# DLRM tower: id rows for the later one-hot steps broadcast by DMA from an int16 DRAM copy, with a shallower table staging ring

A Trainium2 kernel in raw Bass, reviewed for correctness before it was run.

## The reference

~~~python
import numpy as np
import jax
import jax.numpy as jnp
def _softmax(x, axis=-1):
    return jax.nn.softmax(x, axis=axis)
def _gelu(x):
    return jax.nn.gelu(x, approximate=True)
def _silu(x):
    return jax.nn.silu(x)
def _sigmoid(x):
    return jax.nn.sigmoid(x)
def _layernorm(x, axis=-1, eps=1e-05):
    m = jnp.mean(x, axis=axis, keepdims=True)
    v = jnp.var(x, axis=axis, keepdims=True)
    return (x - m) / jnp.sqrt(v + eps)
def _scatter_add(tgt, idx, src, axis=0):
    return tgt.at[idx].add(src)
def _segment_sum(src, seg, n):
    return jax.ops.segment_sum(src, seg, n)
kernel_name = 'mk_dlrm_tower_d1_rec_r8_6b3d88'
def setup_inputs(seed: int=0):
    np.random.seed(seed)
    _w = jnp.asarray
    def _rec_inputs():
        import jax
        import jax.numpy as jnp
        _tk = jax.random.key(seed)
        ids = jnp.stack([jax.random.randint(jax.random.fold_in(_tk, 200 + f), (512,), 0, v, jnp.int32) for f, v in enumerate([125000, 1000, 12500, 1250, 1250, 1000, 1000, 1000, 1250, 1250, 1250, 1000, 1000, 12500, 1000, 1000, 1250, 1250, 12500, 12500, 12500, 12500, 1000, 1000, 1000, 1000])], axis=1)
        tbl_0 = 0.05 * jax.random.normal(jax.random.fold_in(_tk, 500 + 0), (125000, 128), jnp.float32)
        tbl_1 = 0.05 * jax.random.normal(jax.random.fold_in(_tk, 500 + 1), (1000, 128), jnp.float32)
        tbl_2 = 0.05 * jax.random.normal(jax.random.fold_in(_tk, 500 + 2), (12500, 128), jnp.float32)
        tbl_3 = 0.05 * jax.random.normal(jax.random.fold_in(_tk, 500 + 3), (1250, 128), jnp.float32)
        tbl_4 = 0.05 * jax.random.normal(jax.random.fold_in(_tk, 500 + 4), (1250, 128), jnp.float32)
        tbl_5 = 0.05 * jax.random.normal(jax.random.fold_in(_tk, 500 + 5), (1000, 128), jnp.float32)
        tbl_6 = 0.05 * jax.random.normal(jax.random.fold_in(_tk, 500 + 6), (1000, 128), jnp.float32)
        tbl_7 = 0.05 * jax.random.normal(jax.random.fold_in(_tk, 500 + 7), (1000, 128), jnp.float32)
        tbl_8 = 0.05 * jax.random.normal(jax.random.fold_in(_tk, 500 + 8), (1250, 128), jnp.float32)
        tbl_9 = 0.05 * jax.random.normal(jax.random.fold_in(_tk, 500 + 9), (1250, 128), jnp.float32)
        tbl_10 = 0.05 * jax.random.normal(jax.random.fold_in(_tk, 500 + 10), (1250, 128), jnp.float32)
        tbl_11 = 0.05 * jax.random.normal(jax.random.fold_in(_tk, 500 + 11), (1000, 128), jnp.float32)
        tbl_12 = 0.05 * jax.random.normal(jax.random.fold_in(_tk, 500 + 12), (1000, 128), jnp.float32)
        tbl_13 = 0.05 * jax.random.normal(jax.random.fold_in(_tk, 500 + 13), (12500, 128), jnp.float32)
        tbl_14 = 0.05 * jax.random.normal(jax.random.fold_in(_tk, 500 + 14), (1000, 128), jnp.float32)
        tbl_15 = 0.05 * jax.random.normal(jax.random.fold_in(_tk, 500 + 15), (1000, 128), jnp.float32)
        tbl_16 = 0.05 * jax.random.normal(jax.random.fold_in(_tk, 500 + 16), (1250, 128), jnp.float32)
        tbl_17 = 0.05 * jax.random.normal(jax.random.fold_in(_tk, 500 + 17), (1250, 128), jnp.float32)
        tbl_18 = 0.05 * jax.random.normal(jax.random.fold_in(_tk, 500 + 18), (12500, 128), jnp.float32)
        tbl_19 = 0.05 * jax.random.normal(jax.random.fold_in(_tk, 500 + 19), (12500, 128), jnp.float32)
        tbl_20 = 0.05 * jax.random.normal(jax.random.fold_in(_tk, 500 + 20), (12500, 128), jnp.float32)
        tbl_21 = 0.05 * jax.random.normal(jax.random.fold_in(_tk, 500 + 21), (12500, 128), jnp.float32)
        tbl_22 = 0.05 * jax.random.normal(jax.random.fold_in(_tk, 500 + 22), (1000, 128), jnp.float32)
        tbl_23 = 0.05 * jax.random.normal(jax.random.fold_in(_tk, 500 + 23), (1000, 128), jnp.float32)
        tbl_24 = 0.05 * jax.random.normal(jax.random.fold_in(_tk, 500 + 24), (1000, 128), jnp.float32)
        tbl_25 = 0.05 * jax.random.normal(jax.random.fold_in(_tk, 500 + 25), (1000, 128), jnp.float32)
        _rk = jax.random.fold_in(_tk, 7)
        r_dense_features = 7.22013e-05 + 1.00017 * jax.random.normal(jax.random.fold_in(_rk, 101), (512, 128), jnp.float32)
        W_top1 = 0.0456912 * jax.random.normal(jax.random.fold_in(_tk, 801), (479, 512), jnp.float32)
        W_top2 = 0.0441942 * jax.random.normal(jax.random.fold_in(_tk, 802), (512, 256), jnp.float32)
        W_top3 = 0.0625 * jax.random.normal(jax.random.fold_in(_tk, 803), (256, 1), jnp.float32)
        b_top1 = jnp.zeros((512,), jnp.float32)
        b_top2 = jnp.zeros((256,), jnp.float32)
        return (r_dense_features, ids, tbl_0, tbl_1, tbl_2, tbl_3, tbl_4, tbl_5, tbl_6, tbl_7, tbl_8, tbl_9, tbl_10, tbl_11, tbl_12, tbl_13, tbl_14, tbl_15, tbl_16, tbl_17, tbl_18, tbl_19, tbl_20, tbl_21, tbl_22, tbl_23, tbl_24, tbl_25, W_top1, b_top1, W_top2, b_top2, W_top3)
    r_dense_features, ids, tbl_0, tbl_1, tbl_2, tbl_3, tbl_4, tbl_5, tbl_6, tbl_7, tbl_8, tbl_9, tbl_10, tbl_11, tbl_12, tbl_13, tbl_14, tbl_15, tbl_16, tbl_17, tbl_18, tbl_19, tbl_20, tbl_21, tbl_22, tbl_23, tbl_24, tbl_25, W_top1, b_top1, W_top2, b_top2, W_top3 = _rec_inputs()
    def _L0_rec_setup():
        import jax, jax.numpy as jnp
        import numpy as np
        FEATURE_NUM = 27
        key = jax.random.key(seed)
        k1, k2 = jax.random.split(key)
        B, N, D = (8192, FEATURE_NUM - 1, 128)
        dense_features = jax.random.normal(k1, (B, D), dtype=jnp.float32)
        sparse_features = jax.random.normal(k2, (B, N, D), dtype=jnp.float32)
        return {'dense_features': dense_features, 'sparse_features': sparse_features}
    _L0_rec_all = _L0_rec_setup()
    _L0_rec_in = {k: v for k, v in _L0_rec_all.items() if k in ()}
    del _L0_rec_all
    return {'r_dense_features': r_dense_features, 'ids': ids, 'tbl_0': tbl_0, 'tbl_1': tbl_1, 'tbl_2': tbl_2, 'tbl_3': tbl_3, 'tbl_4': tbl_4, 'tbl_5': tbl_5, 'tbl_6': tbl_6, 'tbl_7': tbl_7, 'tbl_8': tbl_8, 'tbl_9': tbl_9, 'tbl_10': tbl_10, 'tbl_11': tbl_11, 'tbl_12': tbl_12, 'tbl_13': tbl_13, 'tbl_14': tbl_14, 'tbl_15': tbl_15, 'tbl_16': tbl_16, 'tbl_17': tbl_17, 'tbl_18': tbl_18, 'tbl_19': tbl_19, 'tbl_20': tbl_20, 'tbl_21': tbl_21, 'tbl_22': tbl_22, 'tbl_23': tbl_23, 'tbl_24': tbl_24, 'tbl_25': tbl_25, 'W_top1': W_top1, 'b_top1': b_top1, 'W_top2': W_top2, 'b_top2': b_top2, 'W_top3': W_top3}
def reference(r_dense_features, ids, tbl_0, tbl_1, tbl_2, tbl_3, tbl_4, tbl_5, tbl_6, tbl_7, tbl_8, tbl_9, tbl_10, tbl_11, tbl_12, tbl_13, tbl_14, tbl_15, tbl_16, tbl_17, tbl_18, tbl_19, tbl_20, tbl_21, tbl_22, tbl_23, tbl_24, tbl_25, W_top1, b_top1, W_top2, b_top2, W_top3):
    import jax
    import jax.numpy as jnp
    def _L0_rec_ref(dense_features, sparse_features):
        import jax, jax.numpy as jnp
        import numpy as np
        FEATURE_NUM = 27
        combined = jnp.concatenate([dense_features[:, None, :], sparse_features], axis=1)
        interactions = jnp.einsum('bfd,bgd->bfg', combined, combined)
        iu, ju = jnp.triu_indices(FEATURE_NUM, k=1)
        return interactions[:, iu, ju]
    e = jnp.stack([tbl_0[ids[:, 0]], tbl_1[ids[:, 1]], tbl_2[ids[:, 2]], tbl_3[ids[:, 3]], tbl_4[ids[:, 4]], tbl_5[ids[:, 5]], tbl_6[ids[:, 6]], tbl_7[ids[:, 7]], tbl_8[ids[:, 8]], tbl_9[ids[:, 9]], tbl_10[ids[:, 10]], tbl_11[ids[:, 11]], tbl_12[ids[:, 12]], tbl_13[ids[:, 13]], tbl_14[ids[:, 14]], tbl_15[ids[:, 15]], tbl_16[ids[:, 16]], tbl_17[ids[:, 17]], tbl_18[ids[:, 18]], tbl_19[ids[:, 19]], tbl_20[ids[:, 20]], tbl_21[ids[:, 21]], tbl_22[ids[:, 22]], tbl_23[ids[:, 23]], tbl_24[ids[:, 24]], tbl_25[ids[:, 25]]], axis=1)
    z = _L0_rec_ref(r_dense_features, e)
    z = z.reshape(z.shape[0], -1)
    h = jnp.concatenate([z, r_dense_features], axis=1)
    h = jnp.maximum(h @ W_top1 + b_top1, 0.0)
    h = jnp.maximum(h @ W_top2 + b_top2, 0.0)
    y = h @ W_top3
    return y
_drawn_inputs = setup_inputs
def setup_inputs(seed=0):
    import zlib
    import numpy as np
    out = dict(_drawn_inputs(seed))
    spreads = {'b_top1': (0.0, 0.1), 'b_top2': (0.0, 0.1)}
    factors = {}
    for name, (base, spread) in spreads.items():
        noise = np.random.default_rng([zlib.crc32(name.encode()), seed]).standard_normal(out[name].shape)
        drawn = base * np.exp(spread * noise) if base else spread * noise
        out[name] = jnp.asarray(drawn.astype(out[name].dtype))
    for name, factor in factors.items():
        out[name] = (out[name] * factor).astype(out[name].dtype)
    return out
~~~

## The kernel before

This version passed the check below.

Parts that the change does not touch are left out, as marked.

~~~python
import concourse.bass as bass
from concourse import mybir
from contextlib import ExitStack
N_TABLES = 26
CHUNKS = 8
SELECTED = 12
def dlrm_tower_kernel(nc, ids, ids_rows, dense, sel_tables, tables, second, w1, w2, b2, w3, out):
    f32, f32r, i32 = mybir.dt.float32, mybir.dt.float32r, mybir.dt.int32
    ACT, ALU = mybir.ActivationFunctionType, mybir.AluOpType
    P = 128
    T = ids.shape[1]
    S = len(sel_tables)
    F = S + 1 + len(tables)
    M = len(tables)
    RP = sel_tables[0].shape[0] // CHUNKS
    R = F // 2
    Q = 4
    SLOT = 32
    SB = P // Q
    U = 4
    HB = SB // U
    NS = R + 1
    NK = -(-NS // Q)
    NG = -(-M // Q)
    H1, H2 = w1.shape[2], w2.shape[2]
    C1 = H1 // P
    HH, CH = H1 // 2, C1 // 2
    BP = T * P
    TB = 4
    HT = 4
    RB = 2
    GB = 3
    WS = 2
    WARM = 12
    WV = -(-(NK + 1) // WS)
    LEAD = RP - RP % 16
    table_parts = [slice(0, LEAD), slice(LEAD, RP)]
    steps = [(0,)] + [(1,)] * (1 - S % 2) + [(i, i + 1) for i in range(2 - S % 2, S, 2)]
    NSTEP = len(steps)
    last_single = 1 - S % 2
    def step_of(i):
        return [n for n in range(NSTEP) if i in steps[n]][0]
    def group(q):
        return range(Q * q, min(Q * q + Q, M))
# ... lines 45 to 47 left out
    AFTER = [max(0, min(n - 1, NG)) for n in range(NSTEP + 1)]
# ... lines 49 to 52 left out
    def turns_after(n):
        return turns[AFTER[n]:AFTER[n + 1]]
    bank_of = [4 + n % 2 if n < AFTER[-1] else 3 + (n - AFTER[-1] + 1) % 3 for n in range(len(turns))]
    def user_before(n):
        return max([m for m in range(n) if bank_of[m] == bank_of[n]], default=None)
    def by_act(n):
        return n < AFTER[-1] or (turns[n][-1] is not None and turns[n][1] % 2 == 0)
    def act_turns(n):
        return len([m for m in range(n) if by_act(m)])
    def dve_turns(n):
        return n - act_turns(n)
    def loads(i):
        return sum(len(table_parts) if n < S else 1 for n in range(i % TB, i + 1, TB))
    def piece(i):
        return slice(WS * (i - S), min(WS * (i - S + 1), NK + 1))
    def by_dve(n, c):
        return (CHUNKS - 1) * n + c + 1
    def used(n, c):
        return CHUNKS * n + c + 1
    with ExitStack() as ctx:
        def sb(name, shape, dt=f32):
            return ctx.enter_context(nc.sbuf_tensor(name, shape, dt))
        def sem(name):
            return ctx.enter_context(nc.semaphore(name))
        ids_sb = sb("ids_sb", [P, T, M], i32)
        ids_i = sb("ids_i", [S, BP], i32)
        ids_f = sb("ids_f", [S, BP], f32r)
        ident = sb("ident", [P, P])
        ident_r = sb("ident_r", [S, S], f32r)
        rows = sb("rows", [P, RB, M, P])
        feats = sb("feats", [P, T, SB, Q, SLOT])
        ids_bc = [sb(f"ids_bc{i}", [P, 2, BP]) for i in range(2)]
        tab_hi = [sb(f"tab_hi{i}", [P, CHUNKS, P], f32r) for i in range(HT)]
        tab_lo = [sb(f"tab_lo{i}", [P, CHUNKS, P], f32r) for i in range(HT)]
        onehots = sb("onehots", [P, CHUNKS, 2, BP], f32r)
        stage = [sb(f"stage{i}", [P, CHUNKS * P]) for i in range(TB)]
        distance = sb("distance", [P, 2, BP])
        row_of_i = sb("row_of_i", [RP, CHUNKS], i32)
        row_of = sb("row_of", [RP, CHUNKS])
        dense_sb = sb("dense_sb", [P, T, P])
        dense_hi = sb("dense_hi", [P, T, P], f32r)
        dense_lo = sb("dense_lo", [P, T, P], f32r)
        picked = [sb(f"picked{i}", [P, NK, Q, SB]) for i in range(2)]
        sampled = [ids_bc[i][:, 0, :].rearrange("p (k n) -> p k n", k=NK) for i in range(2)]
        pairs_hi = [sb(f"pairs_hi{i}", [P, NK, P], f32r) for i in range(2)]
        pairs_lo = [sb(f"pairs_lo{i}", [P, NK, P], f32r) for i in range(2)]
        spare = onehots[:].rearrange("p c e n -> p (c e n)")[:, 0:2 * (NK + 1) * H1]
        w1_hi, w1_lo = (spare.rearrange("p (v k n) -> p v k n", v=2, n=H1)[:, v] for v in (0, 1))
# ... lines 101 to 116 left out
        banks = ctx.enter_context(nc.psum_tensor("banks", [P, 8, H1], f32))
# ... lines 118 to 120 left out
            return banks[:, 2 * (n % 2) + k, :]
        def spread_bank(n):
            return 7 if n == 1 and len(steps[n]) == 1 else 6
        def tr_ps(n):
            return banks[:, bank_of[n], :].rearrange("p (c n) -> p c n", n=P)
        def gram_ps(u):
            return banks[:, u % GB, 0:HB * SLOT].rearrange("p (i g) -> p i g", g=SLOT)
        def l1_half(e):
            return l1_ps[:, 0:HH] if e == 0 else banks[:, 1, 0:HH]
        def tab_part(i, part):
            return (tab_lo if part else tab_hi)[i % HT][0:RP, :, :]
        def onehot(n, c):
            at = slice(0, 2) if len(steps[n]) == 2 else slice(n, n + 1)
            return onehots[0:RP, c, at, :]
        def ids_of(n):
            return ids_bc[n % 2][:, 0:len(steps[n]), :]
        ids_loaded = sem("ids_loaded")
        ids_rows_loaded = sem("ids_rows_loaded")
        ids_float = sem("ids_float")
        ident_r_ready = sem("ident_r_ready")
        ids_spread = sem("ids_spread")
        ids_copied = sem("ids_copied")
        small_loaded = sem("small_loaded")
        dense_loaded = sem("dense_loaded")
        second_loaded = sem("second_loaded")
        stage_loaded = [sem(f"stage_loaded{i}") for i in range(TB)]
        gathered = [[sem(f"gathered{t}_{q}") for q in range(NG)] for t in range(T)]
        half_loaded = sem("half_loaded")
        half_hi_ready = sem("half_hi_ready")
        row_numbers = sem("row_numbers")
        hi_ready = sem("hi_ready")
        lo_ready = sem("lo_ready")
        onehot_by_dve = sem("onehot_by_dve")
        distance_ready = sem("distance_ready")
        onehot_by_act = sem("onehot_by_act")
        onehot_used = sem("onehot_used")
        selected_copied = sem("selected_copied")
        zeroed = sem("zeroed")
# ... lines 159 to 185 left out
        def turn_views(t, q):
            w = len(group(q))
            src = tr_ps(turns.index((t, q)))[:, 0:w, :].rearrange("p f n -> p n f")
            dst = feats[:, t, :, :, S + 1 + Q * q:S + 1 + Q * q + w].rearrange("p i s f -> p (i s) f")
# ... lines 190 to 198 left out
        def _(sp):
            sp.dma_start(ids_sb[:], ids).then_inc(ids_loaded, 16)
            sp.dma_start(ids_i[:], ids_rows).then_inc(ids_rows_loaded, 16)
            for i in range(S + WV + 1):
                if i >= TB:
                    sp.wait_ge(lo_ready, i - TB + 1)
                if i < S:
                    src = sel_tables[i].rearrange("(p c) d -> p (c d)", c=CHUNKS)
                    if i == 0:
                        half_row = CHUNKS * P // 2
                        for part in table_parts:
                            sp.dma_start(stage[0][part, 0:half_row], src[part, 0:half_row]).then_inc(half_loaded, 16)
                        for part in table_parts:
                            sp.dma_start(stage[0][part, half_row:], src[part, half_row:]).then_inc(stage_loaded[0], 16)
                    else:
                        for part in table_parts:
                            sp.dma_start(stage[i % TB][part, :], src[part, :]).then_inc(stage_loaded[i % TB], 16)
                else:
                    src = w1[:, piece(i), :] if i < S + WV else w2
                    src = src.rearrange("p c n -> p (c n)")
                    sp.dma_start(stage[i % TB][:, 0:src.shape[1]], src).then_inc(stage_loaded[i % TB], 16)
                if i == 2:
                    sp.dma_start(dense_sb[:].rearrange("d t p -> d (t p)"), dense).then_inc(dense_loaded, 16)
                    sp.dma_start(second_sb[:], second).then_inc(second_loaded, 16)
            sp.dma_start(b2_sb[:], b2[0, :].partition_broadcast(2)).then_inc(small_loaded, 16)
            sp.dma_start(w3_bc[:], w3[0, :].partition_broadcast(P)).then_inc(small_loaded, 16)
            sp.wait_ge(y_rows_ready, 1)
            sp.dma_start(out.rearrange("p t -> t p"), y_rows).then_inc(stored, 16)
            sp.wait_ge(stored, 16)
        @block.gpsimd
        def _(pool):
            nc.gpsimd.memset(ident[:], 0.0).then_inc(zeroed, 1)
            pool.wait_ge(zeroed, 1)
            nc.gpsimd.affine_select(out=ident[:], in_=ident[:], compare_op=ALU.not_equal, fill=1.0, base=0,
                                    pattern=[[-1, P]], channel_multiplier=1).then_inc(ident_ready, 1)
            nc.gpsimd.iota(row_of_i[:], pattern=[[1, CHUNKS]], base=0, channel_multiplier=CHUNKS).then_inc(
                row_numbers, 1)
            pool.wait_ge(ids_loaded, 16)
            for t in range(T):
                for m in range(M):
                    if t >= RB and m % Q == 0:
                        pool.wait_ge(transposed, turns.index((t - RB, m // Q)) + 1)
                    nc.gpsimd.indirect_dma_start(
                        out=rows[:, t % RB, m, :], out_offset=None, in_=tables[m],
                        in_offset=bass.IndirectOffsetOnAxis(ap=ids_sb[:, t, m:m + 1], axis=0),
                    ).then_inc(gathered[t][m // Q], 16)
        @block.tensor
        def _(pe):
# ... lines 247 to 249 left out
            def spread_ids(n):
# ... lines 251 to 253 left out
                elif n > last_single:
                    pe.wait_ge(ids_copied, n)
                for k, i in enumerate(steps[n]):
                    last = nc.tensor.matmul(banks[:, spread_bank(n) + k, :], ident_r[:, i:i + 1].to_broadcast([S, P]), ids_f[:],
                                            start=True, stop=True)
                last.then_inc(ids_spread, 1)
            def select_one(n):
                i, = steps[n]
                if i == 0:
                    pe.wait_ge(half_hi_ready, 1)
                else:
                    pe.wait_ge(hi_ready, i + 1)
                for part in (0, 1):
                    if part == 1:
                        pe.wait_ge(lo_ready, i + 1)
                    for c in range(CHUNKS):
                        if part == 0 and i == 0 and c == CHUNKS // 2:
                            pe.wait_ge(hi_ready, 1)
                        if part == 0 and c < CHUNKS - 1:
                            pe.wait_ge(onehot_by_dve, by_dve(n, c))
                        if part == 0 and c == CHUNKS - 1:
                            pe.wait_ge(onehot_by_act, n + 1)
                        last = nc.tensor.matmul(bank(n, 0), tab_part(i, part)[:, c, :], onehots[0:RP, c, n, :],
                                                start=(part == 0 and c == 0), stop=(part == 1 and c == CHUNKS - 1))
                        if part == 1:
                            last.then_inc(onehot_used, 1)
            def select_pair(n):
                pe.wait_ge(hi_ready, steps[n][1] + 1)
                pe.wait_ge(lo_ready, steps[n][1] + 1)
                if n >= 2:
                    pe.wait_ge(selected_copied, n - 1)
                for c in range(CHUNKS):
                    if c < CHUNKS - 1:
                        pe.wait_ge(onehot_by_dve, by_dve(n, c))
                    else:
                        pe.wait_ge(onehot_by_act, n + 1)
                    for k, i in enumerate(steps[n]):
                        for part in (0, 1):
                            last = nc.tensor.matmul(bank(n, k), tab_part(i, part)[:, c, :], onehots[0:RP, c, k, :],
# ... lines 293 to 295 left out
            def free_turn(n):
                before = user_before(n)
                if before is None:
                    if bank_of[n] == 3:
                        pe.wait_ge(selected_copied, NSTEP)
                elif by_act(before):
                    pe.wait_ge(turn_by_act, act_turns(before + 1))
                else:
                    pe.wait_ge(turn_by_dve, dve_turns(before + 1))
            def transpose_group(t, q):
                n = turns.index((t, q))
                pe.wait_ge(gathered[t][q], 16 * len(group(q)))
                free_turn(n)
                for c, m in enumerate(group(q)):
                    last = nc.tensor.transpose(tr_ps(n)[:, c, :], rows[:, t % RB, m, :], ident[:])
                last.then_inc(transposed, 1)
            def gram(t, h):
                u = U * t + h
                if u == 0:
                    pe.wait_ge(selected_copied, NSTEP)
                    pe.wait_ge(dense_copied, 1)
                if h == 0:
# ... lines 318 to 326 left out
                        last = nc.tensor.matmul(gram_ps(u)[SLOT * s:SLOT * s + F, i, 0:F], x, x, start=True, stop=True)
                last.then_inc(gram_done, 1)
            def move_picked(t):
                n = turns.index(moved(t))
                pe.wait_ge(sampled_ready, t + 1)
                free_turn(n)
                for k in range(NK):
                    last = nc.tensor.transpose(tr_ps(n)[:, k, :], sampled[t % 2][:, k, :], ident[:])
                last.then_inc(transposed, 1)
            def dense_products(t, acc, cols):
                nc.tensor.matmul(acc, dense_hi[:, t, :], w1_hi[:, 0, cols], start=True, stop=False)
                nc.tensor.matmul(acc, dense_hi[:, t, :], w1_lo[:, 0, cols], start=False, stop=False)
                nc.tensor.matmul(acc, dense_lo[:, t, :], w1_hi[:, 0, cols], start=False, stop=False)
            def layer1_dense(t):
                if t == 0:
                    pe.wait_ge(ids_copied, NSTEP)
                    pe.wait_ge(dense_lo_ready, 1)
                    pe.wait_ge(lo_ready, S + 1)
                else:
                    pe.wait_ge(h1_ready, t)
                dense_products(t, l1_ps, slice(0, H1))
            def layer1_hi(t, ks):
                pe.wait_ge(pairs_hi_ready, t + 1)
                for k in ks:
                    if t == 0:
                        pe.wait_ge(lo_ready, S + k // WS + 1)
                    x = pairs_hi[t % 2][:, k - 1, :]
                    nc.tensor.matmul(l1_ps, x, w1_hi[:, k, :], start=False, stop=False)
                    nc.tensor.matmul(l1_ps, x, w1_lo[:, k, :], start=False, stop=False)
            def layer1_lo(t):
                pe.wait_ge(turn_by_dve, dve_turns(turns.index(moved(t)) + 1))
# ... lines 358 to 368 left out
            def layer2_start(t, acc):
# ... lines 370 to 373 left out
                elif t < T - 1:
                    pe.wait_ge(y_ready, t)
                else:
                    pe.wait_ge(picked_by_dve, U * t + 3)
                nc.tensor.matmul(acc, ones[:], b2_rows[:], start=True, stop=False)
            def layer2_hi(t, acc, pieces=range(C1)):
                pe.wait_ge(h1T_hi_ready, t + (1 if pieces[0] == 0 else 2))
                for c in pieces:
                    nc.tensor.matmul(acc, h1T_hi[t % 2][:, c, :], w2_hi[:, c, :], start=False, stop=False)
                    nc.tensor.matmul(acc, h1T_hi[t % 2][:, c, :], w2_lo[:, c, :], start=False, stop=False)
            def layer2_lo(t, acc, pieces=range(C1)):
                n = turns.index((t, None) if t < T - 1 else (t, 0 if pieces[0] == 0 else 1, None))
                pe.wait_ge(turn_by_dve, dve_turns(n + 1))
                for c in pieces:
# ... lines 388 to 416 left out
                pe.wait_ge(h1_ready, T + e)
                free_turn(n)
                for c in range(CH):
                    at = HH * e + P * c
                    last = nc.tensor.transpose(tr_ps(n)[:, c, :], h1[(T - 1) % 2][:, at:at + P], ident[:])
                last.then_inc(transposed, 1)
            pe.wait_ge(ident_ready, 1)
            warm_up(WARM)
            spread_ids(0)
            spread_ids(1)
            for n in range(NSTEP):
                if len(steps[n]) == 1:
                    select_one(n)
                else:
                    select_pair(n)
                if n + 2 < NSTEP:
                    spread_ids(n + 2)
                for t, q in turns_after(n):
                    transpose_group(t, q)
            transpose_group(1, 0)
            transpose_group(1, 1)
            gram(0, 0)
            transpose_group(1, 2)
            gram(0, 1)
            transpose_group(1, 3)
            gram(0, 2)
            layer1_dense(0)
            gram(0, 3)
            move_picked(0)
            for t in range(1, T):
                gram(t, 0)
# ... lines 448 to 475 left out
            last_transpose_hidden(1)
            layer2_lo(T - 1, l2_last[:, 0:H2], range(0, CH))
            layer2_hi(T - 1, l2_last[:, 0:H2], range(CH, C1))
            layer2_lo(T - 1, l2_last[:, 0:H2], range(CH, C1))
            pe.wait_ge(y_ready, T)
            nc.tensor.matmul(l1_ps[0:T, 0:P], y[:], ident[:], start=True, stop=True).then_inc(y_turned, 1)
        @block.scalar
        def _(act):
            def copy_ids(n):
                act.wait_ge(ids_spread, n + 1)
                if n >= 2:
                    act.wait_ge(onehot_by_dve, by_dve(n - 2, CHUNKS - 2))
                    act.wait_ge(onehot_by_act, n - 1)
                first = spread_bank(n)
                nc.scalar.activation(ids_of(n), banks[:, first:first + len(steps[n]), :], ACT.Copy).then_inc(ids_copied, 1)
            def make_hi(i):
                act.wait_ge(stage_loaded[i % TB], 16 * loads(i))
                if i == S + WV:
                    nc.scalar.activation(w2_hi[:].rearrange("p c n -> p (c n)"), stage[i % TB][:],
                                         ACT.Copy).then_inc(hi_ready, 1)
                    return
                if i >= S:
                    act.wait_ge(onehot_used, used(NSTEP - 1, CHUNKS - 1))
                    dst = w1_hi[:, piece(i), :].rearrange("p k n -> p (k n)")
                    nc.scalar.activation(dst, stage[i % TB][:, 0:dst.shape[1]], ACT.Copy).then_inc(hi_ready, 1)
                    return
                if i >= HT:
                    act.wait_ge(onehot_used, used(step_of(i - HT), CHUNKS - 1))
                src = stage[i % TB][0:RP, :].rearrange("p (c d) -> p c d", d=P)
                first = CHUNKS // 2 if i == 0 else 0
                nc.scalar.activation(tab_part(i, 0)[:, first:, :], src[:, first:, :], ACT.Copy).then_inc(hi_ready, 1)
            def make_first_half_hi():
                act.wait_ge(half_loaded, 16 * len(table_parts))
                src = stage[0][0:RP, :].rearrange("p (c d) -> p c d", d=P)
                nc.scalar.activation(tab_part(0, 0)[:, 0:CHUNKS // 2, :], src[:, 0:CHUNKS // 2, :],
                                     ACT.Copy).then_inc(half_hi_ready, 1)
            def make_distance(n):
                if n == 0:
                    act.wait_ge(row_numbers, 2)
                else:
                    act.wait_ge(onehot_by_act, n)
                act.wait_ge(ids_copied, n + 1)
                nc.scalar.activation(distance[0:RP, 0:len(steps[n]), :], ids_of(n)[0:RP], ACT.Abs, scale=-1.0,
                                     bias=row_of[:, CHUNKS - 1:CHUNKS]).then_inc(distance_ready, 1)
            def make_last_onehot(n):
                act.wait_ge(distance_ready, n + 1)
                if n > last_single:
                    act.wait_ge(onehot_used, used(n - 1, CHUNKS - 1))
                nc.scalar.activation(onehot(n, CHUNKS - 1), distance[0:RP, 0:len(steps[n]), :], ACT.Relu, scale=-1.0,
                                     bias=1.0).then_inc(onehot_by_act, 1)
            def copy_selected(n):
                act.wait_ge(onehot_used, used(n, CHUNKS - 1))
                w, first = len(steps[n]), steps[n][0]
                src = banks[:, 2 * (n % 2):2 * (n % 2) + w, :].rearrange("p f n -> p n f")
                dst = feats[:, :, :, :, first:first + w].rearrange("p t i s f -> p (t i s) f")
                nc.scalar.activation(dst, src, ACT.Copy).then_inc(selected_copied, 1)
            def hidden_hi(t, e=None):
                n = turns.index((t, None) if e is None else (t, e, None))
                pieces = slice(0, C1) if e is None else slice(CH * e, CH * (e + 1))
                act.wait_ge(transposed, n + 1)
                if t >= 2:
                    act.wait_ge(layer2_done, t - 1)
                dst = h1T_hi[t % 2][:, pieces, :]
                nc.scalar.activation(dst, tr_ps(n)[:, 0:dst.shape[1], :], ACT.Copy).then_inc(h1T_hi_ready, 1)
            def copy_turn(t, q):
                n = turns.index((t, q))
                if not by_act(n):
                    return
                act.wait_ge(transposed, n + 1)
                src, dst = turn_views(t, q)
                nc.scalar.activation(dst, src, ACT.Copy).then_inc(turn_by_act, 1)
            def copy_picked(t, h):
                act.wait_ge(gram_done, U * t + h + 1)
                if t >= 2:
                    act.wait_ge(sampled_ready, t - 1)
                src, dst = picked_views(t, h, 0)
                nc.scalar.activation(dst, src, ACT.Copy).then_inc(picked_by_act, 1)
            def split_hi(t):
                act.wait_ge(transposed, turns.index(moved(t)) + 1)
                if t >= 2:
                    act.wait_ge(layer1_done, t - 1)
                nc.scalar.activation(pairs_hi[t % 2][:], moved_view(t), ACT.Copy).then_inc(pairs_hi_ready, 1)
            def copy_dense():
                act.wait_ge(dense_loaded, 16)
                nc.scalar.activation(feats[:, :, :, :, S].rearrange("p t i s -> p (t i s)"),
                                     dense_sb[:].rearrange("p t n -> p (t n)"), ACT.Copy).then_inc(dense_copied, 1)
# ... lines 562 to 564 left out
            def prepare_bias():
                act.wait_ge(small_loaded, 32)
                nc.scalar.activation(b2_hi[:], b2_sb[:], ACT.Copy).then_inc(bias_hi_ready, 1)
                nc.scalar.activation(ones[:], ident[0:2, :], ACT.Relu, scale=0.0, bias=1.0).then_inc(ones_ready, 1)
            def relu1(t):
                act.wait_ge(layer1_done, t + 1)
                if t >= 2:
                    act.wait_ge(transposed, turns.index((t - 2, None)) + 1)
                nc.scalar.activation(h1[t % 2], l1_ps, ACT.Relu).then_inc(h1_ready, 1)
            def last_relu1(e):
                act.wait_ge(layer1_done, T + e)
                if e == 0:
                    act.wait_ge(transposed, turns.index((T - 3, None)) + 1)
                nc.scalar.activation(h1[(T - 1) % 2][:, HH * e:HH * (e + 1)], l1_half(e), ACT.Relu).then_inc(
                    h1_ready, 1)
            copy_ids(0)
            make_first_half_hi()
            copy_ids(1)
            make_hi(0)
            make_distance(0)
            make_last_onehot(0)
            for i in steps[1]:
                make_hi(i)
            make_distance(1)
            if last_single == 1:
                make_last_onehot(1)
            for n in range(1, NSTEP):
                if n + 1 < NSTEP:
                    for i in steps[n + 1]:
                        make_hi(i)
                    copy_ids(n + 1)
                if n > last_single:
                    make_last_onehot(n)
                copy_selected(n - 1)
                if n == 3:
                    copy_dense()
                for t, q in turns_after(n - 1):
                    copy_turn(t, q)
                if n + 1 < NSTEP:
                    make_distance(n + 1)
            copy_selected(NSTEP - 1)
            for t, q in turns_after(NSTEP - 1):
                copy_turn(t, q)
            copy_turn(1, 0)
            make_hi(S)
            copy_picked(0, 0)
# ... lines 611 to 638 left out
            hidden_hi(T - 1, 1)
        @block.vector
        def _(dve):
            def make_lo(i):
                dve.wait_ge(hi_ready, i + 1)
                if i == S + WV:
                    nc.vector.tensor_tensor(w2_lo[:].rearrange("p c n -> p (c n)"), stage[i % TB][:],
                                            w2_hi[:].rearrange("p c n -> p (c n)").bitcast(f32),
                                            ALU.subtract).then_inc(lo_ready, 1)
                    return
                if i >= S:
                    hi = w1_hi[:, piece(i), :].rearrange("p k n -> p (k n)")
                    lo = w1_lo[:, piece(i), :].rearrange("p k n -> p (k n)")
                    nc.vector.tensor_tensor(lo, stage[i % TB][:, 0:hi.shape[1]], hi.bitcast(f32),
                                            ALU.subtract).then_inc(lo_ready, 1)
                    return
                if i >= HT:
                    dve.wait_ge(onehot_used, used(step_of(i - HT), CHUNKS - 1))
                src = stage[i % TB][0:RP, :].rearrange("p (c d) -> p c d", d=P)
                nc.vector.tensor_tensor(tab_part(i, 1), src, tab_part(i, 0).bitcast(f32), ALU.subtract).then_inc(
                    lo_ready, 1)
            def make_onehots(n):
                dve.wait_ge(ids_copied, n + 1)
                for c in range(CHUNKS - 1):
                    if n > last_single:
                        dve.wait_ge(onehot_used, used(n - 1, c))
                    nc.vector.tensor_scalar(onehot(n, c), ids_of(n)[0:RP], row_of[:, c:c + 1], None,
                                            ALU.is_equal).then_inc(onehot_by_dve, 1)
            def copy_turn(t, q):
                n = turns.index((t, q))
                if by_act(n):
                    return
                dve.wait_ge(transposed, n + 1)
                src, dst = turn_views(t, q)
                nc.vector.tensor_copy(dst, src).then_inc(turn_by_dve, 1)
            def copy_picked(t, h):
                if t + h == 0:
                    dve.wait_ge(second_ready, 1)
                dve.wait_ge(picked_by_act, U * t + h + 1)
                src, dst = picked_views(t, h, 1)
                at = second_of[:].rearrange("p k j -> p (k j)")[:, 0:NS]
                nc.vector.copy_predicated(dst, at.unsqueeze(2).to_broadcast(list(src.shape)), src).then_inc(
                    picked_by_dve, 1)
            def order_by_sample(t):
                if t == 0:
                    dve.wait_ge(pads_ready, 1)
                    dve.wait_ge(onehot_used, used(NSTEP - 1, CHUNKS - 1))
                if t >= 2:
                    dve.wait_ge(transposed, turns.index(moved(t - 2)) + 1)
                dve.wait_ge(picked_by_dve, U * (t + 1))
                nc.vector.transpose(sampled[t % 2].rearrange("p k n -> p (k n)"),
                                    picked[t % 2][:].rearrange("p k j i -> p (k j i)")).then_inc(sampled_ready, 1)
            def split_lo(t):
                dve.wait_ge(pairs_hi_ready, t + 1)
                if t >= 2:
                    dve.wait_ge(layer1_done, t - 1)
                nc.vector.tensor_tensor(pairs_lo[t % 2][:], moved_view(t), pairs_hi[t % 2][:].bitcast(f32),
                                        ALU.subtract).then_inc(turn_by_dve, 1)
            def hidden_lo(t, e=None):
                n = turns.index((t, None) if e is None else (t, e, None))
                pieces = slice(0, C1) if e is None else slice(CH * e, CH * (e + 1))
                dve.wait_ge(h1T_hi_ready, t + 1 + (e or 0))
                if t >= 2:
                    dve.wait_ge(layer2_done, t - 1)
                dst, hi = h1T_lo[t % 2][:, pieces, :], h1T_hi[t % 2][:, pieces, :]
                nc.vector.tensor_tensor(dst, tr_ps(n)[:, 0:dst.shape[1], :], hi.bitcast(f32),
                                        ALU.subtract).then_inc(turn_by_dve, 1)
            def finish(t):
                if t == 0:
                    dve.wait_ge(small_loaded, 32)
                else:
                    dve.wait_ge(y_ready, t)
                dve.wait_ge(layer2_done, t + 1)
                acc = l2_ps if t < T - 1 else l2_last
                nc.vector.scalar_tensor_tensor(h2w3[:], acc[:, 0:H2], 0.0, w3_bc[:], ALU.max, ALU.mult,
                                               accum_out=y[:, t:t + 1]).then_inc(y_ready, 1)
            dve.wait_ge(row_numbers, 1)
            nc.vector.tensor_copy(row_of[:], row_of_i[:]).then_inc(row_numbers, 1)
            dve.wait_ge(ident_ready, 1)
            nc.vector.tensor_copy(ident_r[:], ident[0:S, 0:S]).then_inc(ident_r_ready, 1)
            nc.vector.tensor_scalar(minus_lower[:], ident[0:2, 1:2], -1.0, None, ALU.mult).then_inc(lower_ready, 1)
            dve.wait_ge(ids_rows_loaded, 16)
            nc.vector.tensor_copy(ids_f[:], ids_i[:]).then_inc(ids_float, 1)
            for i in range(2):
                last = nc.vector.memset(picked[i][:, NK - 1, 2:Q, :], 1.0)
            last.then_inc(pads_ready, 1)
            dve.wait_ge(row_numbers, 2)
            make_onehots(0)
            make_lo(0)
            if last_single == 1:
                make_onehots(1)
                make_lo(1)
            for n in range(last_single + 1, NSTEP):
                for i in steps[n]:
                    make_lo(i)
                make_onehots(n)
            dve.wait_ge(second_loaded, 16)
            nc.vector.tensor_copy(second_of[:], second_sb[:].rearrange("p j k -> p k j")).then_inc(second_ready, 1)
            dve.wait_ge(dense_hi_ready, 1)
            nc.vector.tensor_tensor(dense_lo[:].rearrange("d t (s i) -> d t s i", s=Q),
                                    dense_sb[:].rearrange("d t (i s) -> d t s i", s=Q),
                                    dense_hi[:].bitcast(f32).rearrange("d t (s i) -> d t s i", s=Q),
# ... lines 741 to 752 left out
            for v in range(3, WV + 1):
                make_lo(S + v)
            dve.wait_ge(bias_hi_ready, 1)
            dve.wait_ge(lower_ready, 1)
            nc.vector.scalar_tensor_tensor(b2_rows[:], b2_hi[:].bitcast(f32), minus_lower[:, 0:1], b2_sb[:], ALU.mult,
                                           ALU.add).then_inc(bias_ready, 1)
            for t in range(1, T):
# ... lines 760 to 778 left out
            finish(T - 1)
            dve.wait_ge(y_turned, 1)
            nc.vector.tensor_copy(y_rows.rearrange("t (i s) -> t s i", s=Q),
                                  l1_ps[0:T, 0:P].rearrange("t (s i) -> t s i", s=Q)).then_inc(y_rows_ready, 1)
def kernel(**inputs):
    import numpy as np
    import concourse.bacc as bacc
    from concourse import mybir
    from concourse.bass_utils import run_bass_kernel_spmd as run
    P, F, Q = 128, N_TABLES + 1, 4
    nc = bacc.Bacc("TRN2", target_bir_lowering=False, num_devices=1)
    arrays = {}
    def give(name, a):
        a = np.ascontiguousarray(a)
        arrays[f"in_{name}"] = a
        return nc.dram_tensor(f"in_{name}", a.shape, mybir.dt.from_np(a.dtype), kind="ExternalInput").ap()
    ids = np.asarray(inputs["ids"])
    B = ids.shape[0]
# ... lines 797 to 800 left out
    ids_rows = give("ids_rows", ids[:, chosen].T)
    ids = give("ids", ids[:, others].reshape(B // P, P, len(others)).transpose(1, 0, 2))
    dense = give("dense", np.asarray(inputs["r_dense_features"]).T)
    sel_tables = [give(f"tbl_{n}", np.asarray(inputs[f"tbl_{n}"])) for n in chosen]
    tables = [give(f"tbl_{n}", np.asarray(inputs[f"tbl_{n}"])) for n in others]
    W1 = np.asarray(inputs["W_top1"])
    R = F // 2
    NK = -(-(R + 1) // Q)
    w1 = np.zeros((P, NK + 1, W1.shape[1]), W1.dtype)
    second = np.zeros((Q, 32, Q, NK), np.int32)
    row = {pair: n for n, pair in enumerate((f, g) for f in range(F) for g in range(f + 1, F))}
    left = dict(row)
    for g in range(R + 1):
        for f in range(F):
            second[:, f, g % Q, g // Q] = (f - g) % F > R
            other = g + R if (f - g) % F > R else g
            pair = tuple(sorted((order[f], order[other])))
            if pair in left:
# ... lines 819 to 828 left out
    out = nc.dram_tensor("out_0", (B, 1), mybir.dt.float32, kind="ExternalOutput").ap()
# ... lines 830 to 834 left out
~~~

## The change

The kernel builds one-hot selectors by comparing row numbers with ids that are repeated on all partitions. That broadcast came from an identity matmul into PSUM followed by a ScalarE copy for each step. This version keeps that route for the first `BY_DMA = 3` steps. For the other four steps it writes the ids once to DRAM as int16 and broadcasts each row straight into SBUF with DMAs issued from the Activation queue, which takes work off TensorE and ScalarE. The staging ring goes from four slots to three to make room for the new buffers.

~~~diff
--- before.py
+++ after.py
@@ -25,9 +25,10 @@
     H1, H2 = w1.shape[2], w2.shape[2]
     C1 = H1 // P
     HH, CH = H1 // 2, C1 // 2
     BP = T * P
-    TB = 4
+    TB = 3
+    BY_DMA = 3
     HT = 4
     RB = 2
     GB = 3
     WS = 2
@@ -75,14 +76,17 @@
         def sem(name):
             return ctx.enter_context(nc.semaphore(name))
         ids_sb = sb("ids_sb", [P, T, M], i32)
         ids_i = sb("ids_i", [S, BP], i32)
+        ids_h = sb("ids_h", [S, BP], mybir.dt.int16)
+        ids_short_rows = nc.dram_tensor("ids_short_rows", [S, BP], mybir.dt.int16).ap()
         ids_f = sb("ids_f", [S, BP], f32r)
         ident = sb("ident", [P, P])
         ident_r = sb("ident_r", [S, S], f32r)
         rows = sb("rows", [P, RB, M, P])
         feats = sb("feats", [P, T, SB, Q, SLOT])
         ids_bc = [sb(f"ids_bc{i}", [P, 2, BP]) for i in range(2)]
+        ids_bc_h = [sb(f"ids_bc_h{i}", [P, 2, BP], mybir.dt.int16) for i in range(2)]
         tab_hi = [sb(f"tab_hi{i}", [P, CHUNKS, P], f32r) for i in range(HT)]
         tab_lo = [sb(f"tab_lo{i}", [P, CHUNKS, P], f32r) for i in range(HT)]
         onehots = sb("onehots", [P, CHUNKS, 2, BP], f32r)
         stage = [sb(f"stage{i}", [P, CHUNKS * P]) for i in range(TB)]
@@ -132,15 +136,18 @@
         def onehot(n, c):
             at = slice(0, 2) if len(steps[n]) == 2 else slice(n, n + 1)
             return onehots[0:RP, c, at, :]
         def ids_of(n):
-            return ids_bc[n % 2][:, 0:len(steps[n]), :]
+            return (ids_bc if n < BY_DMA else ids_bc_h)[n % 2][:, 0:len(steps[n]), :]
         ids_loaded = sem("ids_loaded")
         ids_rows_loaded = sem("ids_rows_loaded")
         ids_float = sem("ids_float")
         ident_r_ready = sem("ident_r_ready")
         ids_spread = sem("ids_spread")
         ids_copied = sem("ids_copied")
+        ids_short = sem("ids_short")
+        ids_kept = sem("ids_kept")
+        ids_landed = [sem(f"ids_landed{i}") for i in range(2)]
         small_loaded = sem("small_loaded")
         dense_loaded = sem("dense_loaded")
         second_loaded = sem("second_loaded")
         stage_loaded = [sem(f"stage_loaded{i}") for i in range(TB)]
@@ -216,8 +223,11 @@
                 else:
                     src = w1[:, piece(i), :] if i < S + WV else w2
                     src = src.rearrange("p c n -> p (c n)")
                     sp.dma_start(stage[i % TB][:, 0:src.shape[1]], src).then_inc(stage_loaded[i % TB], 16)
+                if i == 1:
+                    sp.wait_ge(ids_short, 1)
+                    sp.dma_start(ids_short_rows, ids_h[:]).then_inc(ids_kept, 16)
                 if i == 2:
                     sp.dma_start(dense_sb[:].rearrange("d t p -> d (t p)"), dense).then_inc(dense_loaded, 16)
                     sp.dma_start(second_sb[:], second).then_inc(second_loaded, 16)
             sp.dma_start(b2_sb[:], b2[0, :].partition_broadcast(2)).then_inc(small_loaded, 16)
@@ -338,9 +348,9 @@
                 nc.tensor.matmul(acc, dense_hi[:, t, :], w1_lo[:, 0, cols], start=False, stop=False)
                 nc.tensor.matmul(acc, dense_lo[:, t, :], w1_hi[:, 0, cols], start=False, stop=False)
             def layer1_dense(t):
                 if t == 0:
-                    pe.wait_ge(ids_copied, NSTEP)
+                    pe.wait_ge(ids_copied, BY_DMA)
                     pe.wait_ge(dense_lo_ready, 1)
                     pe.wait_ge(lo_ready, S + 1)
                 else:
                     pe.wait_ge(h1_ready, t)
@@ -428,9 +438,9 @@
                 if len(steps[n]) == 1:
                     select_one(n)
                 else:
                     select_pair(n)
-                if n + 2 < NSTEP:
+                if n + 2 < BY_DMA:
                     spread_ids(n + 2)
                 for t, q in turns_after(n):
                     transpose_group(t, q)
             transpose_group(1, 0)
@@ -487,8 +497,16 @@
                     act.wait_ge(onehot_by_dve, by_dve(n - 2, CHUNKS - 2))
                     act.wait_ge(onehot_by_act, n - 1)
                 first = spread_bank(n)
                 nc.scalar.activation(ids_of(n), banks[:, first:first + len(steps[n]), :], ACT.Copy).then_inc(ids_copied, 1)
+            def load_ids(n):
+                act.wait_ge(ids_kept, 16)
+                if n >= BY_DMA + 2:
+                    act.wait_ge(onehot_by_dve, by_dve(n - 2, CHUNKS - 2))
+                    act.wait_ge(onehot_by_act, n - 1)
+                for k, i in enumerate(steps[n]):
+                    act.dma_start(ids_bc_h[n % 2][:, k, :], ids_short_rows[i, :].partition_broadcast(P)).then_inc(
+                        ids_landed[n % 2], 16)
             def make_hi(i):
                 act.wait_ge(stage_loaded[i % TB], 16 * loads(i))
                 if i == S + WV:
                     nc.scalar.activation(w2_hi[:].rearrange("p c n -> p (c n)"), stage[i % TB][:],
@@ -513,9 +531,12 @@
                 if n == 0:
                     act.wait_ge(row_numbers, 2)
                 else:
                     act.wait_ge(onehot_by_act, n)
-                act.wait_ge(ids_copied, n + 1)
+                if n < BY_DMA:
+                    act.wait_ge(ids_copied, n + 1)
+                else:
+                    act.wait_ge(ids_landed[n % 2], 16 * 2 * ((n - BY_DMA) // 2 + 1))
                 nc.scalar.activation(distance[0:RP, 0:len(steps[n]), :], ids_of(n)[0:RP], ACT.Abs, scale=-1.0,
                                      bias=row_of[:, CHUNKS - 1:CHUNKS]).then_inc(distance_ready, 1)
             def make_last_onehot(n):
                 act.wait_ge(distance_ready, n + 1)
@@ -589,11 +610,14 @@
             if last_single == 1:
                 make_last_onehot(1)
             for n in range(1, NSTEP):
                 if n + 1 < NSTEP:
+                    if n + 1 >= BY_DMA:
+                        load_ids(n + 1)
                     for i in steps[n + 1]:
                         make_hi(i)
-                    copy_ids(n + 1)
+                    if n + 1 < BY_DMA:
+                        copy_ids(n + 1)
                 if n > last_single:
                     make_last_onehot(n)
                 copy_selected(n - 1)
                 if n == 3:
@@ -657,9 +681,12 @@
                 src = stage[i % TB][0:RP, :].rearrange("p (c d) -> p c d", d=P)
                 nc.vector.tensor_tensor(tab_part(i, 1), src, tab_part(i, 0).bitcast(f32), ALU.subtract).then_inc(
                     lo_ready, 1)
             def make_onehots(n):
-                dve.wait_ge(ids_copied, n + 1)
+                if n < BY_DMA:
+                    dve.wait_ge(ids_copied, n + 1)
+                else:
+                    dve.wait_ge(ids_landed[n % 2], 16 * 2 * ((n - BY_DMA) // 2 + 1))
                 for c in range(CHUNKS - 1):
                     if n > last_single:
                         dve.wait_ge(onehot_used, used(n - 1, c))
                     nc.vector.tensor_scalar(onehot(n, c), ids_of(n)[0:RP], row_of[:, c:c + 1], None,
@@ -718,8 +745,9 @@
             nc.vector.tensor_copy(ident_r[:], ident[0:S, 0:S]).then_inc(ident_r_ready, 1)
             nc.vector.tensor_scalar(minus_lower[:], ident[0:2, 1:2], -1.0, None, ALU.mult).then_inc(lower_ready, 1)
             dve.wait_ge(ids_rows_loaded, 16)
             nc.vector.tensor_copy(ids_f[:], ids_i[:]).then_inc(ids_float, 1)
+            nc.vector.tensor_copy(ids_h[:], ids_i[:]).then_inc(ids_short, 1)
             for i in range(2):
                 last = nc.vector.memset(picked[i][:, NK - 1, 2:Q, :], 1.0)
             last.then_inc(pads_ready, 1)
             dve.wait_ge(row_numbers, 2)
~~~

## The check

The check is the build for the chip, then a run in the instruction-level simulator with its race detector on. The run must end, and the outputs must be finite and agree with the reference within bounds. The ways it can end:

A. it passes
B. a data race: two accesses to the same memory (SBUF, PSUM or DRAM) that nothing orders, a PSUM bank conflict among them
C. a semaphore race: a wait that different increments can meet, or an increment or clear that is not ordered with a wait and can change what the wait sees
D. deadlock or hang: instructions wait on each other for ever, whether the build finds the cycle, the simulator stops, or the run times out
E. NaN or inf turns up in an output or on the way
F. wrong values: finite, but they differ from the reference by more than the check allows
G. a read of memory that was never written or still holds another tile's data, or an access out of bounds
H. the build refuses the kernel: no space, an operand or instruction that the hardware rules do not allow, or a check of the builder such as low-precision accumulation
I. the chip stops the program with an error

## The review, before the run

Sizes used: S=12, M=14, F=27, T=4, BP=512, RP=125, NSTEP=7, last_single=1, WV=3. The steps are (0), (1), (2,3), (4,5), (6,7), (8,9), (10,11). Steps 3 to 6 take the new route.

**DRAM scratch.** VectorE writes `ids_h`. SP issues the store after `sp.wait_ge(ids_short, 1)`. ScalarE issues the broadcasts after `act.wait_ge(ids_kept, 16)`, the full count of the only DMA on that semaphore. All 12×512 elements are written before any read. Safe.

**`ids_bc_h` reuse.** Steps 3 and 5 use slot 1, steps 4 and 6 slot 0.
- `load_ids(5)` waits for `by_dve(3, 6)` = 28, all seven VectorE comparisons of step 3, and for `onehot_by_act` ≥ 4. The latter is `make_last_onehot(3)`, which itself follows `make_distance(3)`.
- `load_ids(6)` waits for 35 and 5 in the same way. Both readers of each slot are covered.

**`ids_landed` counts.** Each step posts two DMAs of 16. The wait `16 * 2 * ((n - BY_DMA) // 2 + 1)` gives 32, 32, 64, 64 for n = 3..6. Each threshold needs every DMA issued so far on that semaphore. The second pair starts only after both engines have passed their wait for 32, so no stray increment can meet a wait.

**`ids_copied` now stops at 3.**
- The visible waits are `copy_ids`-derived ones for n<3, `spread_ids(2)` (≥ 2) and `layer1_dense(0)`, changed to `BY_DMA`.
- The last reader of spread banks 6 and 7 is `copy_ids(2)`, so 3 is enough before those banks can be reused.
- `order_by_sample(0)` still waits for the last `onehot_used` before it overwrites `ids_bc`, which also covers the step 2 readers.

**Staging ring at TB=3.**
- SP waits for `lo_ready >= i - 2`, and `make_lo` follows `make_hi`, so both readers are finished.
- `loads(15)` on slot 0 counts loads 0, 3, 6, 9 (two each) plus 12 and 15, which is 10. SP posts 10 increments of 16 there. Table 0's first half goes to `half_loaded` instead.

**Deadlock.**
- In ScalarE trip n, `make_hi(2n+1)` needs `make_lo(2n-2)`. That sits behind `make_onehots(n-1)` and needs TensorE to finish step n-2. Step n-2 needs `make_last_onehot(n-2)`, issued two trips earlier, so there is no cycle.
- `load_ids(5)` now comes before `make_hi(8)`. It needs `make_onehots(3)`, which depends on tables 4 and 5 and on step 2, all from earlier trips.
- SP's new wait depends on VectorE, which needs only Pool's setup and `ids_rows`, already issued by SP.
- Load 15 now needs `make_lo(12)`, whose `make_hi(S)` comes right after the selection phase.

**PSUM.** Selected results use banks 0–3, early transposes 4–5, spreads 6–7. Dropping the later spreads removes accesses and leaves the `selected_copied` and `free_turn` guards alone.

**Dtypes and numerics.** Ids are below 1000, exact in int16 and fp32. The vector-engine scalar-operand page of the Trainium skill says stream elements are converted to fp32 and pointer scalars may keep their own dtype, so int16 against fp32 `row_of` compares exactly. ScalarE computes `Abs(row - id)` in fp32. `ids_short_rows[i, :].partition_broadcast(P)` has the destination's [128, 512] shape and the form already used for `b2` and `w3`.

**SBUF space.** The ring gives back 4096 bytes per partition. `ids_h` costs 1024 and `ids_bc_h` 4096, so the net is +1024. Visible allocations before the change sum to about 197,456 bytes, against the usable space of about 208 KiB named on the Trainium skill's SBUF page. Hidden allocations must already be tight. With 8 KiB for w2 or the transposed hidden tiles, plus about 5.8 KiB of bias and small rows, the total before is near 211.4 KB and there is room for 1024 more. This depends on lines not shown.

**Least trust.** The SBUF total comes first. Next are omitted views that might alias a `stage` slot, where w2 moves from slot 3 to slot 0. `distance`, with its two 512-wide fp32 halves, is the more natural home for `h1`. A `dram_tensor` call without `kind` is a smaller build risk.

Chances: A 86%, B 3%, C 1%, D 2%, E 0.5%, F 1%, G 1%, H 5%, I 0.5%.

Forecast: A

## The result

The version passed the check.

## An earlier try

An earlier version of this change deadlocked:

~~~text
DeadlockException: Deadlock detected!
simulate(): machine quiescent with 13 timeline(s) still parked — deadlock:
  core 0 I-1485: parked on SemWait { wait: SyncWait { sync_type: semaphore, id: 113, ant_name: Some("stage_loaded0"), wait_mode: sem_ge_imm, wait_value: Some(96), wait_reg: None }, receive_overhead_ns: 4 }
  core 0 I-1717: parked on SemWait { wait: SyncWait { sync_type: semaphore, id: 135, ant_name: Some("hi_ready"), wait_mode: sem_ge_imm, wait_value: Some(7), wait_reg: None }, receive_overhead_ns: 11 }
  core 0 I-240: parked on SemWait { wait: SyncWait { sync_type: semaphore, id: 145, ant_name: Some("transposed"), wait_mode: sem_ge_imm, wait_value: Some(3), wait_reg: None }, receive_overhead_ns: 8 }
  core 0 I-471: parked on DeviceAcquire { device: Engine { engine: PE, component: WAIT_STAGE }, role: OTHER, parts: DeviceParts { mask: 65535, mode: 0 } }
  core 0 I-471: parked on SemWait { wait: SyncWait { sync_type: semaphore, id: 139, ant_name: Some("onehot_by_act"), wait_mode: sem_ge_imm, wait_value: Some(4), wait_reg: None }, receive_overhead_ns: 29 }
[cut]
~~~

From that version to this one:

~~~diff
--- before.py
+++ after.py
@@ -218,30 +218,21 @@
                         for part in table_parts:
                             sp.dma_start(stage[0][part, half_row:], src[part, half_row:]).then_inc(stage_loaded[0], 16)
                     else:
                         for part in table_parts:
                             sp.dma_start(stage[i % TB][part, :], src[part, :]).then_inc(stage_loaded[i % TB], 16)
                 else:
                     src = w1[:, piece(i), :] if i < S + WV else w2
                     src = src.rearrange("p c n -> p (c n)")
                     sp.dma_start(stage[i % TB][:, 0:src.shape[1]], src).then_inc(stage_loaded[i % TB], 16)
-                n = BY_DMA + i - TB
-                if BY_DMA <= n < NSTEP:
-                    if n == BY_DMA:
-                        sp.wait_ge(ids_short, 1)
-                        sp.dma_start(ids_short_rows, ids_h[:]).then_inc(ids_kept, 16)
-                        sp.wait_ge(ids_kept, 16)
-                    if n >= BY_DMA + 2:
-                        sp.wait_ge(onehot_by_dve, by_dve(n - 2, CHUNKS - 2))
-                        sp.wait_ge(onehot_by_act, n - 1)
-                    for k, m in enumerate(steps[n]):
-                        sp.dma_start(ids_bc_h[n % 2][:, k, :], ids_short_rows[m, :].partition_broadcast(P)).then_inc(
-                            ids_landed[n % 2], 16)
+                if i == 1:
+                    sp.wait_ge(ids_short, 1)
+                    sp.dma_start(ids_short_rows, ids_h[:]).then_inc(ids_kept, 16)
                 if i == 2:
                     sp.dma_start(dense_sb[:].rearrange("d t p -> d (t p)"), dense).then_inc(dense_loaded, 16)
                     sp.dma_start(second_sb[:], second).then_inc(second_loaded, 16)
             sp.dma_start(b2_sb[:], b2[0, :].partition_broadcast(2)).then_inc(small_loaded, 16)
             sp.dma_start(w3_bc[:], w3[0, :].partition_broadcast(P)).then_inc(small_loaded, 16)
             sp.wait_ge(y_rows_ready, 1)
             sp.dma_start(out.rearrange("p t -> t p"), y_rows).then_inc(stored, 16)
             sp.wait_ge(stored, 16)
         @block.gpsimd
@@ -501,18 +492,26 @@
         @block.scalar
         def _(act):
             def copy_ids(n):
                 act.wait_ge(ids_spread, n + 1)
                 if n >= 2:
                     act.wait_ge(onehot_by_dve, by_dve(n - 2, CHUNKS - 2))
                     act.wait_ge(onehot_by_act, n - 1)
                 first = spread_bank(n)
                 nc.scalar.activation(ids_of(n), banks[:, first:first + len(steps[n]), :], ACT.Copy).then_inc(ids_copied, 1)
+            def load_ids(n):
+                act.wait_ge(ids_kept, 16)
+                if n >= BY_DMA + 2:
+                    act.wait_ge(onehot_by_dve, by_dve(n - 2, CHUNKS - 2))
+                    act.wait_ge(onehot_by_act, n - 1)
+                for k, i in enumerate(steps[n]):
+                    act.dma_start(ids_bc_h[n % 2][:, k, :], ids_short_rows[i, :].partition_broadcast(P)).then_inc(
+                        ids_landed[n % 2], 16)
             def make_hi(i):
                 act.wait_ge(stage_loaded[i % TB], 16 * loads(i))
                 if i == S + WV:
                     nc.scalar.activation(w2_hi[:].rearrange("p c n -> p (c n)"), stage[i % TB][:],
                                          ACT.Copy).then_inc(hi_ready, 1)
                     return
                 if i >= S:
                     act.wait_ge(onehot_used, used(NSTEP - 1, CHUNKS - 1))
                     dst = w1_hi[:, piece(i), :].rearrange("p k n -> p (k n)")
@@ -606,18 +605,20 @@
             make_distance(0)
             make_last_onehot(0)
             for i in steps[1]:
                 make_hi(i)
             make_distance(1)
             if last_single == 1:
                 make_last_onehot(1)
             for n in range(1, NSTEP):
                 if n + 1 < NSTEP:
+                    if n + 1 >= BY_DMA:
+                        load_ids(n + 1)
                     for i in steps[n + 1]:
                         make_hi(i)
                     if n + 1 < BY_DMA:
                         copy_ids(n + 1)
                 if n > last_single:
                     make_last_onehot(n)
                 copy_selected(n - 1)
                 if n == 3:
                     copy_dense()
~~~

## Which parts matter

Each of these was run through the same check:

- the change without its part at lines 593 to 722 (from `for i in steps[n + 1]:`) of the kernel before: deadlocked ("DeadlockException: Deadlock detected! / simulate(): machine quiescent with 9 timeline(s) still parked — deadlock: /   core 0 I-1443: parked on SemWait { wait: SyncWait { sync_type: semaphore, id: 115, ant_name: Some("stage_loaded2"), wait_mode: sem_ge_imm, wait_value: Some(32), wait_reg: None }, receive_overhead_ns: 8 }")

## Why

Sizes in brief: S=12, TB=3, BY_DMA=3, and the steps are (0), (1), (2,3), (4,5), (6,7), (8,9), (10,11). ScalarE's trip n prepares the tables of step n+1.

**Engine that waits to reuse an id buffer.** This is the place that decided the matter. The earlier try had the same broadcasts on SP, inside the table stream, with `n = BY_DMA + i - TB`, which is n = i.
- At i=5, SP first issues load 5. It then reaches `sp.wait_ge(onehot_by_dve, by_dve(n - 2, CHUNKS - 2))` (28) and `sp.wait_ge(onehot_by_act, n - 1)` (4). Load 6 comes only after these.
- The fourth `onehot_by_act` increment is `make_last_onehot(3)`, in ScalarE's trip 3. In code order it stands after `make_hi(6)` and `make_hi(7)` of the same trip.
- `make_hi(6)` waits for slot 0. Loads 0, 3 and 6 post two increments each, so the wait is 16·6 = 96. The printed line `stage_loaded0` with 96 is this wait.

ScalarE therefore waits for SP's load 6, and SP waits for a ScalarE instruction behind that wait. The other lines agree. `hi_ready` 7 fits VectorE's `make_lo(6)`, which comes after `make_onehots(3)`, so SP's first wait was already met. `onehot_by_act` 4 fits TensorE's `select_pair(3)`. SP's own line is not in the printed part.

In this version `load_ids(n + 1)` runs on ScalarE. `load_ids(5)`, in trip 4, needs `onehot_by_act` ≥ 4, which the same engine produced in trip 3. Its other wait, 28, is `make_onehots(3)`. That depends on tables 4 and 5, on `load_ids(3)` and on TensorE's step 2, all fed by trips 1 and 2. Calling `load_ids(n + 2)` at the same place in trip n would make ScalarE wait for its own later instruction, from step 5 on (not run).

**SP's remaining wait.** `sp.wait_ge(ids_short, 1)` stands after table 1's loads and before load 2. The run with a part left out removed, among other things, the `ids_h` copy that raises `ids_short`. It stopped with `stage_loaded2` waiting for 32, which is `make_hi(2)`: load 2 never came. That run dropped the `load_ids` calls and VectorE's new wait as well, but a stuck load 2 fits the missing increment. In this version the copy stands before `make_onehots(0)` and `make_lo(0)`. It needs only Pool's setup and `ids_rows`, which SP issued before the loop. Placed behind `make_lo(2)` it would close a cycle, because table 2 lies behind SP's wait (not run).

**DRAM scratch.** `act.wait_ge(ids_kept, 16)` is the full count of the only store, so the broadcasts read finished rows.

**Shared landing semaphores.** The waits on `ids_landed[n % 2]` are 32, 32, 64, 64. Each equals every increment issued so far on that slot. Before the second pair is issued, both readers of the slot have finished, hence have passed their wait for 32. With one semaphore for both slots, step 3's count would rest on `load_ids(4)` being issued only after ScalarE's wait in `make_distance(3)`, as the code orders them (not run).

**`ids_copied`.** Only steps 0 to 2 now raise it. `layer1_dense(0)` was changed to `pe.wait_ge(ids_copied, BY_DMA)`; with NSTEP=7 left there, TensorE would never go on (not run).

**Not settled.** The ring of three and the int16 type passed with the rest and were not varied alone. The choice of tables is in lines left out, but the one-hots only find ids below `RP * CHUNKS` = 1000, well inside int16. The runs do not show that ScalarE is the only workable home for the loads.

## On a chip

The simulator pass does not settle whether the store to DRAM and the broadcasts come back soon enough to gain time on a chip: the DMA page of the Trainium skill gives each transfer about 2 µs of fixed cost, mostly completion latency. The order of store, broadcast and comparison rests on full semaphore counts in the code; no chip run is shown.

## The review in hindsight

The forecast was right. The steps that decided it were in the deadlock part: "`load_ids(5)` now comes before `make_hi(8)`", traced back to earlier trips, and "SP's new wait depends on VectorE, which needs only Pool's setup and `ids_rows`, already issued by SP." The earlier try shows that the first was the question to ask, though it locked on the other wait, `onehot_by_act` ≥ 4, which the review names under `ids_bc_h` reuse without giving its trip. The run with a part left out shows the weight of the second.

One link was missing from the proof. For ScalarE's trip n the review followed only the load behind `make_hi(2n+1)`. `make_hi` also has `act.wait_ge(onehot_used, used(step_of(i - HT), CHUNKS - 1))`. For table 6, in trip 3, that is step 2, whose last one-hot comes from trip 2, so this closes too, one trip back.

The slot-0 count of 10 was worked out correctly. The SBUF total rested partly on guessed sizes for hidden buffers; the build accepted it.

## What to carry to other kernels

When DMA issue moves onto a queue that also feeds a load stream, list what stands behind each new wait on that queue, and check that nothing there is needed by the instruction the wait is for. In the earlier try a buffer-reuse wait on SP stood before a table load that ScalarE needed ahead of the awaited one-hot, and both stopped. A single wait for a producer in such a stream can be met only if the producer depends on none of the later loads, through its inputs or through its own engine's order; in the run without the increment, load 2 never came.
